# A change to a kernel

A Trainium2 kernel in raw Bass. Each change is traced through the code before it is run; then its result is given, and at the end why.

## The inputs

From the reference program:

~~~python
kernel_name = 'mk_seq_postln_d1_jaxref_r4_00a8a4'
_drawn_inputs = setup_inputs
def setup_inputs(seed: int=0):
    np.random.seed(seed)
    _w = jnp.asarray
    def _L0_attn_setup():
        import jax, jax.numpy as jnp
        import numpy as np
        import math
        D_MODEL = 1024
        NUM_HEADS = 32
        NUM_KV_HEADS = 8
        HEAD_DIM = D_MODEL // NUM_HEADS
        GROUP = NUM_HEADS // NUM_KV_HEADS
        SEQ_LEN = 512
        BATCH = 2
        ROPE_THETA = 10000.0
        def apply_rope(x, start_pos=0):
            b, h, s, hd = x.shape
            inv_freq = 1.0 / ROPE_THETA ** (jnp.arange(0, hd, 2, dtype=jnp.float32) / hd)
            pos = jnp.arange(start_pos, start_pos + s, dtype=jnp.float32)
            ang = pos[:, None] * inv_freq[None, :]
            cos = jnp.cos(ang).astype(x.dtype)
            sin = jnp.sin(ang).astype(x.dtype)
            xr = x[..., 0::2]
            xi = x[..., 1::2]
            out_r = xr * cos - xi * sin
            out_i = xr * sin + xi * cos
            return jnp.stack([out_r, out_i], axis=-1).reshape(b, h, s, hd)
        key = jax.random.key(seed)
        ks = jax.random.split(key, 5)
        qkv_dim = HEAD_DIM * (NUM_HEADS + 2 * NUM_KV_HEADS)
        scale = 1.0 / math.sqrt(D_MODEL)
        return {'x': jax.random.normal(ks[0], (BATCH, SEQ_LEN, D_MODEL), jnp.float32), 'w_qkv': jax.random.normal(ks[1], (qkv_dim, D_MODEL), jnp.float32) * scale, 'b_qkv': jax.random.normal(ks[2], (qkv_dim,), jnp.float32) * 0.01, 'w_o': jax.random.normal(ks[3], (D_MODEL, D_MODEL), jnp.float32) * scale, 'b_o': jax.random.normal(ks[4], (D_MODEL,), jnp.float32) * 0.01}
    _L0_attn_in = _L0_attn_setup()
    def _L0_ffn_setup():
        import jax, jax.numpy as jnp
        import numpy as np
        B, L, H, Dh, M = (4, 512, 16, 64, 256)
        D = H * Dh
        key = jax.random.key(seed)
        kx, ku, kd, kp = jax.random.split(key, 4)
        x = jax.random.normal(kx, (B, L, D), dtype=jnp.float32)
        up = jax.random.normal(ku, (H, Dh, M), dtype=jnp.float32)
        down = jax.random.normal(kd, (H, M, Dh), dtype=jnp.float32)
        perm = jax.random.permutation(kp, D)
        return {'x': x, 'up': up, 'down': down, 'perm': perm}
    _L0_ffn_in = _L0_ffn_setup()
    _d = {'L0_attn_x': _L0_attn_in['x'], 'L0_attn_w_qkv': _L0_attn_in['w_qkv'], 'L0_attn_b_qkv': _L0_attn_in['b_qkv'], 'L0_attn_w_o': _L0_attn_in['w_o'], 'L0_attn_b_o': _L0_attn_in['b_o'], 'L0_ffn_up': _L0_ffn_in['up'], 'L0_ffn_down': _L0_ffn_in['down'], 'L0_ffn_perm': _L0_ffn_in['perm']}
    _x0 = _d['L0_attn_x']
    _d['L0_attn_x'] = jax.random.normal(jax.random.fold_in(jax.random.key(seed), 1), (2, 2048, 1024), dtype=_x0.dtype)
    del _x0
    return _d
def setup_inputs(seed=0):
    import zlib
    import numpy as np
    out = dict(_drawn_inputs(seed))
    spreads = {}
    factors = {'L0_attn_b_qkv': 4.73, 'L0_attn_b_o': 5.895}
    for name, (base, spread) in spreads.items():
        noise = np.random.default_rng([zlib.crc32(name.encode()), seed]).standard_normal(out[name].shape)
        drawn = base * np.exp(spread * noise) if base else spread * noise
        out[name] = jnp.asarray(drawn.astype(out[name].dtype))
    for name, factor in factors.items():
        out[name] = (out[name] * factor).astype(out[name].dtype)
    return out
~~~

## The kernel

This version passes the check below. Parts that the changes do not touch are left out, as marked.

~~~python
from contextlib import ExitStack
import concourse.bass as bass
import numpy as np
from concourse import mybir
from concourse.alu_op_type import AluOpType as ALU
F32 = mybir.dt.float32
F32R = mybir.dt.float32r
I32 = mybir.dt.int32
U32 = mybir.dt.uint32
ACT = mybir.ActivationFunctionType
AX = mybir.AxisListType
P = 128
B, S, D = 2, 2048, 1024
T = B * S
H, KV, HD = 32, 8, 32
HALF = HD // 2
CH = 512
NCH = T // CH
CPB = S // CH
KT = D // P
NKV = KV * HD
QK_PAIRS = (H + KV) * HALF // P
HPT = P // HALF
EPS = 1e-5
LOWEST = -3.0e38
FH, FD, FM = 16, 64, 256
DMA = 16
def ds(start, size):
    return bass.ds(start, size)
def wait_apart(eng, sem, value, passed):
    eng.wait_ge(sem, value)
    eng.sem_inc(passed, 1)
def project(nc, x_chunks, wqkvT, bias_qk, bias_v, cos, sin, qk_halves, v_keys):
    with ExitStack() as ctx:
        def sb(name, shape, dt):
            return ctx.enter_context(nc.sbuf_tensor(name, shape, dt))
        def sem(name):
            return ctx.enter_context(nc.semaphore(name))
# ... lines 39 to 54 left out
        ps_qk = ctx.enter_context(nc.psum_tensor("ps_qk", [P, 2, 2, CH], F32))
        ps_v = ctx.enter_context(nc.psum_tensor("ps_v", [P, 2, CH], F32))
# ... lines 57 to 80 left out
        def _(sp):
            def load_x(c):
                sp.dma_start(x_in[:, :, :], x_chunks[ds(c, 1)].rearrange("c (k p) t -> p (c k) t", p=P)).then_inc(x_loaded, DMA)
# ... lines 84 to 91 left out
            sp.sem_inc(qk_stored, 4 * DMA)
            for i in range(2):
                sp.sem_inc(v_stored[i], DMA)
            for it in range(ITER):
                for u in range(2):
                    c = it * 2 + u
                    tok = (c % CPB) * CH
                    sp.wait_ge(rope_mul, c * QK_PAIRS + 2)
                    sp.dma_start(trig[:, 0, :], cos[:, ds(tok, CH)]).then_inc(trig_loaded, DMA)
                    sp.dma_start(trig[:, 1, :], sin[:, ds(tok, CH)]).then_inc(trig_loaded, DMA)
                    sp.wait_ge(x_split, c + 1)
                    load_x((c + 1) % NCH)
                    for j in range(QK_PAIRS):
                        sp.wait_ge(rope_lo, c * QK_PAIRS + j + 2)
                        for v in range(4):
                            sp.dma_start(qk_halves[ds(c // CPB, 1), j * HPT:(j + 1) * HPT, v, :, ds(tok, CH)]
                                         .rearrange("b h i t -> (b h) i t"),
                                         halves[:, v, :].bitcast(F32)).then_inc(qk_stored, DMA)
                    for t in range(CH // P):
                        sp.wait_ge(v_added, c * 4 + t + 5)
                        sp.dma_start(v_keys[ds(c // CPB, 1), :, :, ds((c % CPB) * 4 + t, 1), :]
                                     .rearrange("b g p k d -> p (b g) (k d)"),
                                     v_out[:, t % 2, :].rearrange("p (g d) -> p g d", d=HD)).then_inc(v_stored[t % 2], DMA)
# ... lines 115 to 119 left out
        def _(act):
            def split_w(n):
                act.wait_ge(w_loaded[n % 2], DMA * (n // 2 + 1))
                act.activation(w_hi[:, rows_of(n), cols_of(n)], w_in[:, n % 2, :, :], ACT.Copy).then_inc(w_hi_done, 1)
            def split_x(c, u):
                act.wait_ge(x_loaded, (c + 1) * DMA)
                act.wait_ge(v_ready, c * 2)
                act.activation(x_hi[:, u, :, :], x_in[:, :, :], ACT.Copy).then_inc(x_hi_done, 1)
# ... lines 128 to 130 left out
            act.activation(x_hi[:, 0, :, :], x_in[:, :, :], ACT.Copy).then_inc(x_hi_done, 1)
            for n in range(2, 2 * NB):
                split_w(n)
            for it in range(ITER):
                for u in range(2):
                    c = it * 2 + u
                    for j in range(QK_PAIRS):
# ... lines 138 to 142 left out
                        act.activation(halves[:, 0:2, :], rot, ACT.Copy).then_inc(rope_hi, 1)
        @block.gpsimd
        def _(pool):
            pool.sem_inc(rope_lo, 1)
            for it in range(ITER):
                for u in range(2):
                    for j in range(QK_PAIRS):
                        n = (it * 2 + u) * QK_PAIRS + j
                        pool.wait_ge(rope_mul, n + 3)
                        pool.tensor_tensor(prod[:, 0, :], prod[:, 0, :], prod[:, 2, :], ALU.subtract).then_inc(rope_sum, 1)
                        pool.tensor_tensor(prod[:, 1, :], prod[:, 1, :], prod[:, 3, :], ALU.add).then_inc(rope_sum, 1)
# ... lines 154 to 156 left out
        def _(dve):
            dve.sem_inc(rope_mul, 2)
            dve.sem_inc(v_added, 4)
# ... lines 160 to 172 left out
            for it in range(ITER):
                for u in range(2):
                    c = it * 2 + u
                    for j in range(QK_PAIRS):
# ... lines 177 to 183 left out
                        for k, (part, table) in enumerate(((0, 0), (1, 0), (1, 1), (0, 1))):
                            ins = dve.scalar_tensor_tensor(
                                out=prod[:, k, :], in0=ps_qk[:, j % 2 if u == 0 else (j + QK_PAIRS) % 2, part, :],
                                scalar=bqk[:, 2 * j + part:2 * j + part + 1], in1=trig[:, table, :],
                                op0=ALU.add, op1=ALU.mult)
                        ins.then_inc(rope_mul, 1)
                    for t in range(CH // P):
# ... lines 191 to 193 left out
                        dve.tensor_tensor(v_out[:, t % 2, :], ps_v[:, t // 2, (t % 2) * NKV:(t % 2 + 1) * NKV],
                                          bv[:, :], ALU.add).then_inc(v_added, 1)
        @block.tensor
        def _(pe):
            pe.sem_inc(v_ready, 2)
            for it in range(ITER):
                for u in range(2):
                    c = it * 2 + u
                    pe.wait_ge(x_split, c + 1)
                    for j in range(QK_PAIRS):
                        n = c * QK_PAIRS + j
                        pe.wait_ge(w_split, 2 * (j + 1))
                        pe.wait_ge(rope_mul, n + 1)
                        for part in range(2):
                            cols = slice((2 * j + part) * P, (2 * j + part + 1) * P)
                            terms = [(w, x, k) for k in range(KT) for w, x in ((w_hi, x_hi), (w_hi, x_lo), (w_lo, x_hi))]
                            for i, (w, x, k) in enumerate(terms):
                                ins = pe.matmul(ps_qk[:, j % 2 if u == 0 else (j + QK_PAIRS) % 2, part, :], w[:, k, cols], x[:, u, k, :],
                                                start=(i == 0), stop=(i == len(terms) - 1))
                        ins.then_inc(qk_ready, 1)
                    pe.wait_ge(w_split, 2 * NB)
                    for t in range(CH // P):
                        if t % 2 == 0:
                            pe.wait_ge(v_added, c * 4 + t + 2)
                        cols = slice(2 * QK_PAIRS * P, NW)
                        terms = [(w, x, k) for k in range(KT) for w, x in ((w_hi, x_hi), (w_lo, x_hi), (w_hi, x_lo))]
                        for i, (w, x, k) in enumerate(terms):
                            ins = pe.matmul(ps_v[:, t // 2, (t % 2) * NKV:(t % 2 + 1) * NKV],
                                            x[:, u, k, t * P:(t + 1) * P], w[:, k, cols],
                                            start=(i == 0), stop=(i == len(terms) - 1))
# ... lines 224 to 245 stand in the diff
    return units + [("rows", CPB - 1)]
# ... lines 247 to 303 stand in the diff
        inverses_out = sem("inverses_out")
        wo_index_in = sem("wo_index_in")
        wo_gathered = sem("wo_gathered")
        wo_turned = sem("wo_turned")
        wo_hi_done = sem("wo_hi_done")
# ... lines 309 to 439 stand in the diff
                w = min(CH, (t + 1) * P - g * CH)
                if g == t * P // CH:
                    wait_apart(dve, m_ready, p * NUNIT + n + 1, dve_passed)
                    dve.tensor_tensor_reduce(scratch[:, n % MB, 0:w], ps_m[:, n % MB, 0:w], causal[:, CH - w:CH], 1.0, LOWEST,
                                             ALU.add, ALU.max, part_max[:, j, t, g:g + 1]).then_inc(m_used, 1)
# ... lines 445 to 451 stand in the diff
                dve.wait_ge(m_used, p * NUNIT + n + 1 + MB)
                dve.tensor_reduce(neg_max[:, :, :], part_max[:, :, c * TPC:(c + 1) * TPC, :], AX.X, ALU.max, negate=True).then_inc(max_step, 1)
                dve.wait_ge(max_step, done + 1)
                dve.tensor_copy(max_halves[:, 0, :, :], neg_max[:, :, :]).then_inc(max_step, 1)
                dve.wait_ge(max_step, done + 2)
# ... lines 457 to 503 stand in the diff
                    pe.wait_ge(wo_split, i - 3)
                for t in range(CH // P):
# ... lines 506 to 556 stand in the diff
    def __init__(self, nc, ctx, ones, number, added, ahead):
        def sem(name):
            return ctx.enter_context(nc.semaphore(f"{name}_{number}"))
        self.ones, self.added, self.ahead = ones, added, ahead
        self.squares = ctx.enter_context(nc.sbuf_tensor(f"norm_squares_{number}", [P, KT, CH], F32))
        self.total = ctx.enter_context(nc.sbuf_tensor(f"norm_total_{number}", [P, 2, CH], F32))
        self.mean = ctx.enter_context(nc.sbuf_tensor(f"norm_mean_{number}", [P, CH], F32))
        self.root = ctx.enter_context(nc.sbuf_tensor(f"norm_root_{number}", [P, CH], F32))
        self.eps = ctx.enter_context(nc.sbuf_tensor(f"norm_eps_{number}", [P, 1], F32))
        self.psum = ctx.enter_context(nc.psum_tensor(f"norm_psum_{number}", [P, 2, CH], F32))
        self.tallied = sem("norm_tallied")
        self.summed = sem("norm_summed")
        self.centred = sem("norm_centred")
        self.squared = sem("norm_squared")
        self.rooted = sem("norm_rooted")
        self.scaled = sem("norm_scaled")
    def start_pe(self, pe):
        pe.sem_inc(self.summed, 2)
    def start_dve(self, dve):
        dve.sem_inc(self.scaled, 1)
    def add(self, pool, n, i, tile, src):
        total = self.total[:, i, :]
        before = n * 2 * (KT - 1) + i * (KT - 1) + tile - 1
        if tile == 1:
            pool.wait_ge(self.summed, 2 * n + 1 + i)
            pool.tensor_tensor(total, src[:, 0, :], src[:, 1, :], ALU.add).then_inc(self.tallied, 1)
        else:
            pool.wait_ge(self.tallied, before)
            pool.tensor_tensor(total, total, src[:, tile, :], ALU.add).then_inc(self.tallied, 1)
    def pool_z(self, pool, n, z, tiles):
        for tile in tiles:
            pool.wait_ge(self.added, n * KT + tile + 1 + self.ahead)
            self.add(pool, n, 0, tile, z)
    def pool_squares(self, pool, n):
        for tile in range(1, KT):
            pool.wait_ge(self.squared, n * NPIECE + tile // PIECE + 1)
            self.add(pool, n, 1, tile, self.squares)
    def pe(self, pe, n, i):
        pe.wait_ge(self.tallied, (n * 2 + i + 1) * (KT - 1))
        pe.matmul(self.psum[:, i, :], self.ones, self.total[:, i, :], start=True, stop=True).then_inc(self.summed, 1)
    def pe_squares(self, pe, n):
        for tile in range(KT):
            pe.wait_ge(self.squared, n * NPIECE + tile // PIECE + 1)
            ins = pe.matmul(self.psum[:, 1, :], self.ones, self.squares[:, tile, :], start=(tile == 0), stop=(tile == KT - 1))
        ins.then_inc(self.summed, 1)
    def piece(self, z, i):
        return z[:, i * PIECE:(i + 1) * PIECE, :]
    def dve_centre(self, dve, n, z):
        dve.wait_ge(self.summed, n * 2 + 3)
        dve.tensor_scalar(self.mean[:, :], self.psum[:, 0, :], 1.0 / D, None, ALU.mult).then_inc(self.centred, 1)
# ... lines 607 to 613 left out
    def act_root(self, act, n):
        act.wait_ge(self.summed, n * 2 + 4)
        act.wait_ge(self.scaled, n * (NPIECE + 1) + 1)
        act.activation(self.root[:, :], self.psum[:, 1, :], ACT.Sqrt, bias=self.eps[:, :], scale=1.0 / D).then_inc(self.rooted, 1)
    def dve_invert(self, dve, n):
        dve.wait_ge(self.rooted, n + 1)
        dve.reciprocal(self.root[:, :], self.root[:, :]).then_inc(self.scaled, 1)
# ... lines 621 to 626 left out
def chunks(eng, chunk, slots, before, after):
    for c in range(before):
        chunk(c, c % slots, c, True)
    assert (NCH - before - after) % slots == 0
    for it in range((NCH - before - after) // slots):
        for u in range(slots):
            chunk(it * slots + u + before, (u + before) % slots, before, True)
    for c in range(NCH - after, NCH):
        chunk(c, c % slots, before, c < NCH - 1)
ZS = 3
def mix(nc, x_chunks, att_o, att_l, att_inv, w_hi, w_lo, bias_o, perm, x1_hi, x1_lo):
    with ExitStack() as ctx:
        def sb(name, shape, dt):
            return ctx.enter_context(nc.sbuf_tensor(name, shape, dt))
        def sem(name):
            return ctx.enter_context(nc.semaphore(name))
# ... lines 643 to 650 left out
        rows = sb("rows3", [P, KT], I32)
        ones = sb("ones3", [P, P], F32)
        ps = ctx.enter_context(nc.psum_tensor("ps3", [P, 4, CH], F32))
# ... lines 654 to 656 left out
        sums_in = sem("sums_in3")
        inverted = sem("inverted3")
# ... lines 659 to 676 left out
        norm = Norm(nc, ctx, ones[:, :], 1, tile_used, 4)
        sums = norm.mean[:, :]
        block = ctx.enter_context(nc.Block())
        @block.sync
        def _(sp):
            def att_source(c, tiles):
                return att_o[ds(c // CPB, 1), tiles.start * P // HD:tiles.stop * P // HD, :, ds((c % CPB) * CH, CH)] \
                    .rearrange("b (k h) d t -> (b h d) k t", h=P // HD)
            def inv_source(c, k):
                return att_inv[ds(c // CPB, 1), k * P // HD:(k + 1) * P // HD, ds((c % CPB) * CH, CH)] \
                    .rearrange("b h t -> (b h) t").unsqueeze(1).to_broadcast([P // HD, HD, CH])
            def load_att(c):
                sp.dma_start(att[:, :, :], att_source(c, slice(0, KT))).then_inc(att_loaded, DMA)
# ... lines 690 to 693 left out
            def store(c, slot):
                for done, x1, src, stored in ((x_hi_done, x1_hi, x_hi[:, :, :].bitcast(F32), hi_stored),
# ... lines 696 to 724 left out
        def _(act):
# ... lines 726 to 749 left out
        def _(pool):
# ... lines 751 to 779 left out
        def _(dve):
# ... lines 781 to 838 left out
        def _(pe):
# ... lines 840 to 842 left out
            def chunk(c, slot, past, more):
                for m in range(KT):
                    pe.wait_ge(tile_used, c * KT + m + 1)
                    for k in range(KT):
                        if m == 0:
                            pe.wait_ge(a_split, c * KT + k + 1)
                        for i, (w, a) in enumerate(((w_hi, a_hi), (w_hi, a_lo), (w_lo, a_hi))):
                            ins = pe.matmul(ps[:, m % 4, :], w[:, k, m * P:(m + 1) * P], a[:, k, :],
# ... lines 851 to 862 left out
def feed(nc, x1_hi, x1_lo, perm, up, down, eye_pair, out):
    with ExitStack() as ctx:
        def sb(name, shape, dt):
            return ctx.enter_context(nc.sbuf_tensor(name, shape, dt))
        def sem(name):
            return ctx.enter_context(nc.semaphore(name))
        MT = FM // P
        NP2 = FH // 2
        GROUPS = 4
# ... lines 872 to 880 left out
        rows = sb("rows4", [P, KT], I32)
        ones = sb("ones4", [P, P], F32)
        ps_u = ctx.enter_context(nc.psum_tensor("ps_u", [P, 2, MT, CH], F32))
        ps_d = ctx.enter_context(nc.psum_tensor("ps_d", [P, 2, CH], F32))
# ... lines 885 to 905 left out
        def heads(g):
            return slice(g * HPG, (g + 1) * HPG)
        @block.sync
        def _(sp):
            def load(c, slot, groups=range(GROUPS)):
                for g in groups:
                    for half, src in enumerate((x1_hi, x1_lo)):
                        sp.dma_start(t_st[half * FD:(half + 1) * FD, slot, heads(g), :].bitcast(F32),
                                     src[ds(c, 1), heads(g).start * FD:heads(g).stop * FD, :]
                                     .rearrange("c (h d) t -> d (c h) t", d=FD)).then_inc(t_loaded[slot][g], DMA)
# ... lines 916 to 930 left out
        def _(act):
# ... lines 932 to 956 left out
        def _(pool):
# ... lines 958 to 989 left out
        def _(dve):
# ... lines 991 to 1024 left out
        def _(pe):
            pe.sem_inc(down_ready, 2)
            norm.start_pe(pe)
            def down_pair(c, i, slot):
# ... lines 1029 to 1033 left out
                for m in range(MT):
                    for half in range(2):
                        h = 2 * i + half
                        ins = pe.matmul(ps_d[half * FD:(half + 1) * FD, i % 2, :], w_dn[:, h, m, :], act_out[:, h % 4, m, :],
                                        start=False, stop=(m == MT - 1), skip_group_check=True)
                ins.then_inc(down_ready, 1)
            def chunk(c, slot, past, more):
                for h in range(FH):
# ... lines 1042 to 1046 left out
                    for m in range(MT):
                        for i, w in enumerate((up_hi, up_lo)):
                            ins = pe.matmul(ps_u[:, h % 2, m, :], w[:, h, m * P:(m + 1) * P], t_st[:, slot, h, :], start=(i == 0), stop=(i == 1))
# ... lines 1050 to 1066 left out
def build(nc, arrays, phases=4):
# ... lines 1068 to 1074 left out
    qk_halves = kept("qk_halves", [B, H + KV, 4, HALF, S])
    v_keys = kept("v_keys", [B, KV, P, S // P, HD])
    att_o = kept("att_o", [B, H, HD, S])
    att_l = kept("att_l", [B, H, S])
# ... lines 1079 to 1091 left out
def host_layout(L0_attn_x, L0_attn_w_qkv, L0_attn_b_qkv, L0_attn_w_o, L0_attn_b_o, L0_ffn_up, L0_ffn_down, L0_ffn_perm):
    c = np.ascontiguousarray
    rows = np.arange((H + KV) * HD).reshape(QK_PAIRS, HPT, HALF, 2).transpose(0, 3, 1, 2).reshape(-1)
    perm = np.asarray(L0_ffn_perm)
    order = np.concatenate([rows, np.arange((H + KV) * HD, (H + 2 * KV) * HD)])
# ... lines 1097 to 1123 left out
~~~

## The check

Each version is built for the chip and then run in the instruction-level simulator with its race detector on. The run must end, and the outputs must be finite and agree with the reference within bounds. A version can fail by a data race, a semaphore race, a deadlock, NaN or inf, wrong values, a read of memory that it has not written, or a refusal by the build. The simulator fills memory that was never written with NaN and refuses most reads of bytes that still belong to an earlier tile. The race detector takes semaphore waits and drains, with what follows from them, as order. Queue order serves between TensorE's matmuls and transposes, except in the row-tile case below; on another engine it does not order a compute instruction's write after an earlier compute instruction's read, whatever the distance. It also counts as data races, when nothing orders them, two engines on one PSUM bank and 32-partition quadrant, reads included; two matmuls from different row tiles of one tiling mode into one bank and quadrant; and two Pool instructions in which different Q7 cores both read or both write the same 16 partitions, the cores being counted from each operand's start partition. A wait on an engine's compute instruction covers its earlier compute instructions. Most reads of SBUF or PSUM bytes last written under another tensor's name are refused, padding included.

## Change 1, to the kernel above

~~~diff
--- before.py
+++ after.py
@@ -224,22 +224,24 @@
                         if t % 2 == 1:
                             ins.then_inc(v_ready, 1)
 QT = S // P
-SLOTS = 2
-NPAIR = B * H // 2
+NQ = B * KV
+GRP = H // KV
 STEPS = [(c, kt) for c in range(CPB) for kt in range((c + 1) * CH // P)]
 NSTEP = len(STEPS)
+TOTAL = NQ * NSTEP
 CHUNK_END = [STEPS.index((c, (c + 1) * CH // P - 1)) + 1 for c in range(CPB)]
 ROWS = 3 * HD
-RING = 4
-OB, MB = 1, 3
+RING = 5
+MB = 2
 TPC = CH // P
 ROWS_AFTER = 5
-LEAD = 17
+LEAD = 20
 LAG = 2
+SUM_LAG = 4
 def units_of_maxima():
     units = []
     for c in range(CPB):
-        mine = [(j, t, g) for t in range(c * TPC, (c + 1) * TPC) for g in range(c + 1) for j in range(2)]
+        mine = [(j, t, g) for t in range(c * TPC, (c + 1) * TPC) for g in range(c + 1) for j in range(GRP)]
         if c:
             mine.insert(ROWS_AFTER, ("rows", c - 1))
         units += mine
@@ -247,57 +249,75 @@
 UNITS = units_of_maxima()
 NUNIT = len(UNITS)
 assert NUNIT % MB == 0
-def units_before(step):
+def units_before(place):
     width = [CH - max(kt * P - c * CH, 0) for c, kt in STEPS]
     width = width[LEAD:] + width[:LEAD]
-    return NUNIT if step == NSTEP else (NUNIT - 1) * sum(width[:step]) // sum(width[:-1])
+    return NUNIT if place == NSTEP else (NUNIT - 1) * sum(width[:place]) // sum(width[:-1])
 EARLY = units_before(NSTEP - LEAD)
-def units_at(step):
-    own = range(units_before(NSTEP - LEAD + step), units_before(NSTEP - LEAD + step + 1)) if step < LEAD else ()
-    nxt = range(units_before(step - LEAD), units_before(step - LEAD + 1)) if step >= LEAD else ()
-    return own, nxt
-BETWEEN = {0: (0, 0, 0, 0), 1: (0, 0, 0, 1), 2: (0, 1, 0, 1), 3: (1, 1, 0, 1), 4: (1, 1, 1, 1)}
-EARLY_ROWS = [c for c in range(CPB) if UNITS.index(("rows", c)) < EARLY]
+def units_at(x):
+    p, step = divmod(x, NSTEP)
+    if step < LEAD:
+        return p, range(units_before(NSTEP - LEAD + step), units_before(NSTEP - LEAD + step + 1))
+    if p + 1 < NQ:
+        return p + 1, range(units_before(step - LEAD), units_before(step - LEAD + 1))
+    return p, range(0)
+def step_of_rows(p, c):
+    n = UNITS.index(("rows", c))
+    return next((x for x in range(max(p - 1, 0) * NSTEP, TOTAL) if units_at(x)[0] == p and n in units_at(x)[1]), -1)
+def place(x):
+    p, step = divmod(x, NSTEP)
+    c, kt = STEPS[step]
+    return p, c, kt, max(kt * P - c * CH, 0)
+def ends_chunk(x):
+    return 0 <= x < TOTAL and x % NSTEP + 1 in CHUNK_END
 def attend(nc, qk_halves, v_keys, identity, w_o, perm, wo_hi, wo_lo, att_o, att_l, att_inv):
     with ExitStack() as ctx:
         def sb(name, shape, dt):
             return ctx.enter_context(nc.sbuf_tensor(name, shape, dt))
         def sem(name):
             return ctx.enter_context(nc.semaphore(name))
-        q_st = sb("q_st", [P, SLOTS, 2, S], F32R)
-        k_st = sb("k_st", [P, SLOTS, S], F32R)
-        v_st = sb("v_st", [P, SLOTS, QT, 2 * HD], F32)
-        probs = sb("probs", [P, RING, 2, CH], F32)
+        q_st = sb("q_st", [P, CPB, GRP, CH], F32R)
+        k_st = sb("k_st", [P, 2, S], F32R)
+        v_st = sb("v_st", [P, 2, QT, HD], F32)
+        probs = sb("probs", [P, RING, GRP, CH], F32)
+        pairs = sb("pairs", [P, 2, GRP, CH], F32)
         o_sb = sb("o_sb", [P, 2, CH], F32)
+        l_sb = sb("l_sb", [P, 2, CH], F32)
+        ones = sb("ones", [P, HD], F32)
         ident = sb("ident", [P, P], F32)
         causal = sb("causal", [P, CH], F32)
         scratch = sb("scratch", [P, MB, CH], F32)
-        part_max = sb("part_max", [P, 2, QT, CPB], F32)
-        neg_max = sb("neg_max", [P, 2, TPC], F32)
-        max_halves = sb("max_halves", [P, 2, 2, TPC], F32R)
-        max_rows = sb("max_rows", [2 * 2 * TPC, P], F32R)
+        part_max = sb("part_max", [P, GRP, QT, CPB], F32)
+        neg_max = sb("neg_max", [P, GRP, TPC], F32)
+        max_halves = sb("max_halves", [P, 2, GRP, TPC], F32R)
+        max_rows = sb("max_rows", [2 * GRP * TPC, P], F32R)
         sums = sb("sums", [P, CH], F32)
         wo_rows = sb("wo_rows", [P, KT], I32)
-        wo_in = sb("wo_in", [P, KT, D], F32)
+        wo_in = probs[:, 0:4, :, :].rearrange("p r h c -> p (r h c)").rearrange("p (k d) -> p k d", k=KT)
         ps_s = ctx.enter_context(nc.psum_tensor("ps_s", [P, 2, 2, CH], F32))
-        ps_o = ctx.enter_context(nc.psum_tensor("ps_o", [P, OB, CH], F32))
+        ps_o = ctx.enter_context(nc.psum_tensor("ps_o", [P, CH], F32))
+        ps_l = ctx.enter_context(nc.psum_tensor("ps_l", [P, CH], F32))
         ps_m = ctx.enter_context(nc.psum_tensor("ps_m", [P, MB, CH], F32))
         causal_ready = sem("causal_ready")
         ones_ready = sem("ones_ready")
         ident_in = sem("ident_in")
-        loaded = [sem(f"loaded{i}") for i in range(SLOTS)]
+        q_loaded = [sem(f"q_loaded{c}") for c in range(CPB)]
+        kv_loaded = [sem(f"kv_loaded{i}") for i in range(2)]
         s_ready = sem("s_ready")
         exp_done = sem("exp_done")
         masked = sem("masked")
         pv_done = sem("pv_done")
+        added = sem("added")
+        summed = sem("summed")
         o_copied = sem("o_copied")
+        l_copied = sem("l_copied")
         o_stored = [sem(f"o_stored{i}") for i in range(2)]
+        l_stored = [sem(f"l_stored{i}") for i in range(2)]
         m_ready = sem("m_ready")
         m_used = sem("m_used")
         max_step = sem("max_step")
         rows_loaded = sem("rows_loaded")
         dve_passed = sem("dve_passed")
-        pool_passed = sem("pool_passed")
         block = ctx.enter_context(nc.Block())
         sums_in = sem("sums_in")
         inverted = sem("inverted")
@@ -309,131 +329,155 @@
         wo_split = sem("wo_split")
         WO_BANKS = [(k, m) for k in range(KT) for m in range(0, D, CH)]
         NDIAG = CPB * TPC
-        LOADS = 7
-        ROW_LOADS = 4
-        def stages(eng, stage):
-            for it in range(NPAIR // 2 - 1):
-                for s in range(SLOTS):
-                    stage(it, s, True)
-            stage(NPAIR // 2 - 1, 0, True, invert=True)
-            stage(NPAIR // 2 - 1, 1, False)
+        Q_LOADS, KV_LOADS, ROW_LOADS = 2, 3, 2
+        def diagonals_to(x):
+            p, step = divmod(x, NSTEP)
+            return p * NDIAG + sum(kt * P >= c * CH for c, kt in STEPS[:step + 1])
         @block.sync
         def _(sp):
-            def where(it, s):
-                return it // KV, it % KV, (it % KV) * 4 + 2 * s
-            def load(it, s):
-                b, g, h = where(it, s)
-                head = qk_halves[ds(b, 1), ds(g + H, 1)].rearrange("b h v i t -> (b h v i) t")
-                sp.dma_start(k_st[0:2 * HD, s, :].bitcast(F32), head).then_inc(loaded[s], DMA)
-                sp.dma_start(k_st[2 * HD:3 * HD, s, :].bitcast(F32), head[0:HD, :]).then_inc(loaded[s], DMA)
-                for j in range(2):
-                    head = qk_halves[ds(b, 1), ds(h + j, 1)].rearrange("b h v i t -> (b h v i) t")
-                    sp.dma_start(q_st[0:HD, s, j, :].bitcast(F32), head[0:HD, :]).then_inc(loaded[s], DMA)
-                    sp.dma_start(q_st[HD:3 * HD, s, j, :].bitcast(F32), head).then_inc(loaded[s], DMA)
-                sp.dma_start(v_st[:, s, :, 0:HD], v_keys[ds(b, 1), ds(g, 1)].rearrange("b g p k d -> (b g p) k d")).then_inc(loaded[s], DMA)
-            def load_rows(p, s, c):
+            def load_q(p, c):
+                b, g = divmod(p, KV)
+                heads = qk_halves[b, g * GRP:(g + 1) * GRP, :, :, c * CH:(c + 1) * CH]
+                sp.dma_start(q_st[0:HD, c, :, :].bitcast(F32), heads[:, 0:2].rearrange("h v i t -> (v i) h t")).then_inc(q_loaded[c], DMA)
+                sp.dma_start(q_st[HD:ROWS, c, :, :].bitcast(F32), heads.rearrange("h v i t -> (v i) h t")).then_inc(q_loaded[c], DMA)
+            def load_kv(p):
+                b, g = divmod(p, KV)
+                head = qk_halves[b, g + H].rearrange("v i t -> (v i) t")
+                sp.dma_start(k_st[0:2 * HD, p % 2, :].bitcast(F32), head).then_inc(kv_loaded[p % 2], DMA)
+                sp.dma_start(k_st[2 * HD:ROWS, p % 2, :].bitcast(F32), head[0:HD, :]).then_inc(kv_loaded[p % 2], DMA)
+                sp.dma_start(v_st[:, p % 2, :, :], v_keys[b, g]).then_inc(kv_loaded[p % 2], DMA)
+            def load_rows(p, c):
                 sp.wait_ge(m_used, p * NUNIT + UNITS.index(("rows", c)) + 1 + MB)
                 for half in range(2):
-                    for j in range(2):
-                        first = (2 * half + j) * TPC
-                        sp.dma_start(q_st[ROWS + half:ROWS + half + 1, s, j, c * CH:(c + 1) * CH].rearrange("a (t q) -> a t q", q=P).bitcast(F32),
-                                     max_rows[first:first + TPC, :].bitcast(F32)).then_inc(rows_loaded, DMA)
-            def store_o(it, s, p, c):
-                b, _, h = where(it, s)
-                sp.wait_ge(o_copied, p * CPB + c + 1 + OB)
-                for j in range(2):
-                    first = 2 * HD * j
-                    sp.dma_start(att_o[ds(b, 1), ds(h + j, 1), :, c * CH:(c + 1) * CH].rearrange("b h d t -> (b h d) t"),
-                                 o_sb[first:first + HD, c % 2, :]).then_inc(o_stored[c % 2], DMA)
-                    sp.dma_start(att_l[ds(b, 1), ds(h + j, 1), c * CH:(c + 1) * CH].rearrange("b h t -> (b h) t"),
-                                 o_sb[first + HD:first + HD + 1, c % 2, :]).then_inc(o_stored[c % 2], DMA)
+                    first = half * GRP * TPC
+                    sp.dma_start(q_st[ROWS + half:ROWS + half + 1, c, :, :].rearrange("a h (t q) -> a (h t) q", q=P).bitcast(F32),
+                                 max_rows[first:first + GRP * TPC, :].bitcast(F32)).then_inc(rows_loaded, DMA)
+            def store_o(x):
+                p, c, _, _ = place(x)
+                b, g = divmod(p, KV)
+                n = p * CPB + c
+                sp.wait_ge(o_copied, n + 1)
+                sp.dma_start(att_o[b, g * GRP:(g + 1) * GRP, :, c * CH:(c + 1) * CH].rearrange("h d t -> (h d) t"),
+                             o_sb[:, n % 2, :]).then_inc(o_stored[n % 2], DMA)
+            def store_l(x):
+                p, c, _, _ = place(x)
+                b, g = divmod(p, KV)
+                n = p * CPB + c
+                sp.wait_ge(l_copied, n + 1)
+                sp.dma_start(att_l[b, g * GRP:(g + 1) * GRP, c * CH:(c + 1) * CH], l_sb[0:P:HD, n % 2, :]).then_inc(l_stored[n % 2], DMA)
             sp.dma_start(wo_rows[:, :], perm).then_inc(wo_index_in, DMA)
+            load_kv(0)
+            load_q(0, 0)
             sp.dma_start(ident[:, :], identity).then_inc(ident_in, DMA)
-            for i in range(2):
-                sp.sem_inc(o_stored[i], 4 * DMA)
-            sp.sem_inc(rows_loaded, ROW_LOADS * DMA)
-            load(0, 0)
-            for c in EARLY_ROWS:
-                load_rows(0, 0, c)
-            def stage(it, s, more, invert=False):
-                p = it * 2 + s
-                late = [c for c in range(CPB) if c not in EARLY_ROWS]
-                load_rows(p, s, late[0])
-                if more:
-                    sp.wait_ge(pv_done, p * NSTEP + RING)
-                    load(*((it, 1) if s == 0 else (it + 1, 0)))
-                if invert:
+            for c in range(1, CPB):
+                load_q(0, c)
+            for c in range(CPB):
+                if step_of_rows(0, c) < 0:
+                    load_rows(0, c)
+            for x in range(TOTAL + SUM_LAG + 1):
+                p, step = divmod(x, NSTEP)
+                if x < TOTAL and step == 2 and p + 1 < NQ:
+                    if p:
+                        sp.wait_ge(pv_done, p * NSTEP)
+                    load_kv(p + 1)
+                if ends_chunk(x - 1) and (x - 1) // NSTEP + 1 < NQ:
+                    sp.wait_ge(s_ready, 2 * x)
+                    load_q((x - 1) // NSTEP + 1, place(x - 1)[1])
+                for q in (p, p + 1):
+                    for c in range(CPB):
+                        if q < NQ and x and step_of_rows(q, c) == x - 1:
+                            load_rows(q, c)
+                if ends_chunk(x - LAG - 1):
+                    store_o(x - LAG - 1)
+                if ends_chunk(x - SUM_LAG - 1):
+                    store_l(x - SUM_LAG - 1)
+                if x == TOTAL // 2 + 10:
                     for i in range(2):
-                        sp.wait_ge(o_stored[i], 4 * DMA * (NPAIR // B * CPB // 2 + 1))
+                        sp.wait_ge(l_stored[i], DMA * (NQ // B * CPB // 2))
                     sp.dma_start(sums[:, :], att_l[0].rearrange("h (q t) -> (h q) t", t=CH)).then_inc(sums_in, DMA)
-                store_o(it, s, p, 0)
-                store_o(it, s, p, 1)
-                for c in late[1:]:
-                    load_rows(p, s, c)
-                for c in EARLY_ROWS[:1] if more else ():
-                    load_rows(p + 1, 1 - s, c)
-                store_o(it, s, p, 2)
-                for c in EARLY_ROWS[1:] if more else ():
-                    load_rows(p + 1, 1 - s, c)
-                if invert:
+                if x == TOTAL // 2 + 24:
                     sp.wait_ge(inverted, 1)
                     sp.dma_start(att_inv[0].rearrange("h (q t) -> (h q) t", t=CH), sums[:, :]).then_inc(inverses_out, DMA)
-                store_o(it, s, p, 3)
-            stages(sp, stage)
             for i in range(2):
-                sp.wait_ge(o_stored[i], 4 * DMA * (NPAIR * CPB // 2 + 1))
+                sp.wait_ge(o_stored[i], DMA * (NQ * CPB // 2))
+                sp.wait_ge(l_stored[i], DMA * (NQ * CPB // 2))
             sp.wait_ge(inverses_out, DMA)
         @block.scalar
         def _(act):
-            act.sem_inc(exp_done, 2)
-            act.sem_inc(o_copied, OB)
             for i, (k, m) in enumerate(WO_BANKS):
                 act.wait_ge(wo_turned, i + 1)
                 act.activation(wo_hi[:, k, m:m + CH], ps_s[:, i // 2 % 2, i % 2, :], ACT.Copy).then_inc(wo_hi_done, 1)
-            def copy_o(p, c):
-                act.wait_ge(pv_done, p * NSTEP + CHUNK_END[c] + RING)
-                act.wait_ge(o_stored[c % 2], (p * 2 + c // 2 + 1) * 4 * DMA)
-                act.activation(o_sb[:, c % 2, :], ps_o[:, c % OB, :], ACT.Copy).then_inc(o_copied, 1)
-            def stage(it, s, more, invert=False):
-                p = it * 2 + s
-                for n, (c, kt) in enumerate(STEPS):
-                    off = max(kt * P - c * CH, 0)
-                    act.wait_ge(s_ready, p * NSTEP + n + 1)
-                    act.wait_ge(pv_done, p * NSTEP + n + 1)
-                    act.activation(probs[:, n % RING, :, off:CH], ps_s[:, n % 2, :, off:CH], ACT.Exp,
+            def exps(x):
+                off = place(x)[3]
+                if x >= RING:
+                    act.wait_ge(pv_done, x - RING + 1)
+                    act.wait_ge(added, 2 * ((x - RING) // 2 + 1))
+                for i in range(2):
+                    act.wait_ge(s_ready, 2 * x + i + 1)
+                    act.activation(probs[:, x % RING, 2 * i:2 * i + 2, off:CH], ps_s[:, i, :, off:CH], ACT.Exp,
                                    scale=HD ** -0.5).then_inc(exp_done, 1)
-                    if c and kt == 0:
-                        copy_o(p, c - 1)
-                copy_o(p, CPB - 1)
-            stages(act, stage)
+            def copy_o(x):
+                n = x // NSTEP * CPB + place(x)[1]
+                act.wait_ge(pv_done, x + 1)
+                if n >= 2:
+                    act.wait_ge(o_stored[n % 2], n // 2 * DMA)
+                act.activation(o_sb[:, n % 2, :], ps_o[:, :], ACT.Copy).then_inc(o_copied, 1)
+            def copy_l(x):
+                n = x // NSTEP * CPB + place(x)[1]
+                act.wait_ge(summed, x // 2 + 1)
+                if n >= 2:
+                    act.wait_ge(l_stored[n % 2], n // 2 * DMA)
+                act.activation(l_sb[:, n % 2, :], ps_l[:, :], ACT.Copy).then_inc(l_copied, 1)
+            for x in range(TOTAL + SUM_LAG):
+                if x < TOTAL:
+                    exps(x)
+                if ends_chunk(x - LAG):
+                    copy_o(x - LAG)
+                if ends_chunk(x - SUM_LAG + 1):
+                    copy_l(x - SUM_LAG + 1)
         @block.gpsimd
         def _(pool):
-            def stage(it, s, more, invert=False):
-                p = it * 2 + s
-                for n, (c, kt) in enumerate(STEPS):
-                    off = kt * P - c * CH
-                    if off >= 0:
-                        wait_apart(pool, exp_done, p * NSTEP + n + 3, pool_passed)
-                        diagonal = probs[:, n % RING, :, off:off + P]
-                        pool.affine_select(out=diagonal, in_=diagonal, compare_op=ALU.is_ge, fill=0.0, base=0,
-                                           pattern=[[0, 2], [1, P]], channel_multiplier=-1).then_inc(masked, 1)
             pool.memset(causal[:, :], 0.0).then_inc(causal_ready, 1)
             pool.wait_ge(causal_ready, 1)
             pool.affine_select(out=causal[:, CH - P:CH], in_=causal[:, CH - P:CH], compare_op=ALU.is_ge, fill=LOWEST,
                                base=0, pattern=[[-1, P]], channel_multiplier=1).then_inc(causal_ready, 1)
+            pool.memset(ones[:, :], 1.0).then_inc(causal_ready, 1)
             pool.wait_ge(wo_index_in, DMA)
-            pool.wait_ge(loaded[0], LOADS * DMA)
+            pool.wait_ge(kv_loaded[0], KV_LOADS * DMA)
+            pool.wait_ge(q_loaded[0], Q_LOADS * DMA)
             for k in range(KT):
                 pool.indirect_dma_start(wo_in[:, k, :], None, w_o,
                                         bass.IndirectOffsetOnAxis(ap=wo_rows[:, k:k + 1].bitcast(U32), axis=0)).then_inc(wo_gathered, DMA)
-            stages(pool, stage)
+            def mask(x):
+                off = place(x)[3]
+                pool.wait_ge(exp_done, 2 * x + 2)
+                diagonal = probs[:, x % RING, :, off:off + P]
+                pool.affine_select(out=diagonal, in_=diagonal, compare_op=ALU.is_ge, fill=0.0, base=0,
+                                   pattern=[[0, GRP], [1, P]], channel_multiplier=-1).then_inc(masked, 1)
+            def add_pair(x):
+                _, c, kt, off = place(x)
+                first = place(x - 1)[3]
+                pool.wait_ge(exp_done, 2 * x + 2)
+                if kt * P >= c * CH:
+                    pool.wait_ge(masked, diagonals_to(x))
+                if x >= 5:
+                    pool.wait_ge(summed, x // 2 - 1)
+                if first < off:
+                    pool.tensor_copy(pairs[:, x // 2 % 2, :, first:off], probs[:, (x - 1) % RING, :, first:off])
+                for i in range(2):
+                    heads = slice(2 * i, 2 * i + 2)
+                    pool.tensor_tensor(pairs[:, x // 2 % 2, heads, off:CH], probs[:, (x - 1) % RING, heads, off:CH],
+                                       probs[:, x % RING, heads, off:CH], ALU.add).then_inc(added, 1)
+            for x in range(TOTAL):
+                _, c, kt, _ = place(x)
+                if kt * P >= c * CH:
+                    mask(x)
+                if x % 2 == 1:
+                    add_pair(x)
         @block.vector
         def _(dve):
-            dve.sem_inc(m_used, MB)
             dve.memset(part_max[:, :, :, :], LOWEST)
-            dve.memset(k_st[ROWS:ROWS + 2, :, :].bitcast(F32), 1.0)
-            dve.memset(v_st[:, :, :, HD:2 * HD], 1.0).then_inc(ones_ready, 1)
-            dve.wait_ge(ones_ready, 1)
+            dve.memset(k_st[ROWS:ROWS + 2, :, :].bitcast(F32), 1.0).then_inc(ones_ready, 1)
             dve.wait_ge(causal_ready, 2)
             def unit(p, n):
                 j, t, g = UNITS[n]
@@ -445,7 +489,7 @@
                 else:
                     dve.wait_ge(m_ready, p * NUNIT + n + 1)
                     dve.tensor_reduce(part_max[:, j, t, g:g + 1], ps_m[:, n % MB, 0:w], AX.X, ALU.max).then_inc(m_used, 1)
-                if n + 1 < NUNIT and (j, t, g) == (1, (c := t // TPC) * TPC + TPC - 1, c):
+                if n + 1 < NUNIT and (j, t, g) == (GRP - 1, (c := t // TPC) * TPC + TPC - 1, c):
                     finish(p, c, n)
             def finish(p, c, n):
                 done = (p * CPB + c) * 3
@@ -457,47 +501,80 @@
                 dve.tensor_tensor(max_halves[:, 1, :, :], neg_max[:, :, :], max_halves[:, 0, :, :].bitcast(F32),
                                   ALU.subtract).then_inc(max_step, 1)
             def rows(p, n):
-                dve.wait_ge(rows_loaded, ROW_LOADS * DMA * (p * CPB + UNITS[n][1] + 1))
+                before = p * CPB + UNITS[n][1]
+                if before:
+                    dve.wait_ge(rows_loaded, ROW_LOADS * DMA * before)
                 dve.wait_ge(m_ready, p * NUNIT + n + 1)
-                dve.tensor_copy(max_rows[:, :], ps_m[0:4 * TPC, n % MB, 0:P]).then_inc(m_used, 1)
+                dve.tensor_copy(max_rows[:, :], ps_m[0:2 * GRP * TPC, n % MB, 0:P]).then_inc(m_used, 1)
             def maxima(p, ns):
                 for n in ns:
                     (rows if UNITS[n][0] == "rows" else unit)(p, n)
+            dve.sem_inc(m_used, MB)
             maxima(0, range(EARLY))
             for i, (k, m) in enumerate(WO_BANKS):
                 dve.wait_ge(wo_hi_done, i + 1)
                 dve.tensor_tensor(wo_lo[:, k, m:m + CH], ps_s[:, i // 2 % 2, i % 2, :], wo_hi[:, k, m:m + CH].bitcast(F32),
                                   ALU.subtract).then_inc(wo_split, 1)
-            def stage(it, s, more, invert=False):
-                p = it * 2 + s
-                for step in range(NSTEP):
-                    own, nxt = units_at(step)
-                    maxima(p, own)
-                    if more:
-                        maxima(p + 1, nxt)
-                    if invert and step == NSTEP // 2:
-                        dve.wait_ge(sums_in, DMA)
-                        dve.reciprocal(sums[:, :], sums[:, :]).then_inc(inverted, 1)
-            stages(dve, stage)
+            for x in range(TOTAL):
+                maxima(*units_at(x))
+                if x == TOTAL // 2 + 16:
+                    dve.wait_ge(sums_in, DMA)
+                    dve.reciprocal(sums[:, :], sums[:, :]).then_inc(inverted, 1)
         @block.tensor
         def _(pe):
-            def unit(p, s, n):
+            def unit(p, n):
                 pe.wait_ge(m_used, p * NUNIT + n + 1)
                 if UNITS[n][0] == "rows":
                     pe.wait_ge(max_step, (p * CPB + UNITS[n][1]) * 3 + 3)
-                    pe.transpose(ps_m[0:4 * TPC, n % MB, 0:P], max_halves[:, :, :, :].rearrange("p a j t -> p (a j t)").bitcast(F32),
+                    pe.transpose(ps_m[0:2 * GRP * TPC, n % MB, 0:P], max_halves[:, :, :, :].rearrange("p a j t -> p (a j t)").bitcast(F32),
                                  ident[:, :]).then_inc(m_ready, 1)
                 else:
                     j, t, g = UNITS[n]
+                    c = t // TPC
+                    if (j, t % TPC, g) == (0, 0, 0):
+                        pe.wait_ge(q_loaded[c], (p + 1) * Q_LOADS * DMA)
+                        if c == 0:
+                            pe.wait_ge(kv_loaded[p % 2], (p // 2 + 1) * KV_LOADS * DMA)
                     w = min(CH, (t + 1) * P - g * CH)
-                    pe.matmul(ps_m[:, n % MB, 0:w], q_st[0:ROWS, s, j, t * P:(t + 1) * P],
-                              k_st[0:ROWS, s, g * CH:g * CH + w], start=True, stop=True).then_inc(m_ready, 1)
-            pe.sem_inc(pv_done, RING)
+                    pe.matmul(ps_m[:, n % MB, 0:w], q_st[0:ROWS, c, j, t % TPC * P:(t % TPC + 1) * P],
+                              k_st[0:ROWS, p % 2, g * CH:g * CH + w], start=True, stop=True).then_inc(m_ready, 1)
+            def scores(x, j):
+                p, c, kt, off = place(x)
+                if j % 2 == 0:
+                    if j == 0 and kt == 0:
+                        pe.wait_ge(rows_loaded, (p * CPB + c + 1) * ROW_LOADS * DMA)
+                    if x:
+                        pe.wait_ge(exp_done, 2 * (x - 1) + j // 2 + 1)
+                ins = pe.matmul(ps_s[:, j // 2, j % 2, off:CH], k_st[0:ROWS + 2, p % 2, kt * P:(kt + 1) * P],
+                                q_st[0:ROWS + 2, c, j, off:CH], start=True, stop=True)
+                if j % 2 == 1:
+                    ins.then_inc(s_ready, 1)
+            def values(x):
+                p, c, kt, off = place(x)
+                if kt == 0 and x:
+                    pe.wait_ge(o_copied, p * CPB + c)
+                pe.wait_ge(exp_done, 2 * x + 2)
+                if kt * P >= c * CH:
+                    pe.wait_ge(masked, diagonals_to(x))
+                for j in range(GRP):
+                    ins = pe.matmul(ps_o[j * HD:(j + 1) * HD, off:CH], v_st[:, p % 2, kt, :], probs[:, x % RING, j, off:CH],
+                                    start=(kt == 0), stop=ends_chunk(x), skip_group_check=True)
+                ins.then_inc(pv_done, 1)
+            def pair_sums(x):
+                p, c, kt, _ = place(x)
+                off = place(x - 1)[3]
+                if kt == 1 and x > 1:
+                    pe.wait_ge(l_copied, p * CPB + c)
+                pe.wait_ge(added, 2 * (x // 2 + 1))
+                for j in range(GRP):
+                    ins = pe.matmul(ps_l[j * HD:(j + 1) * HD, off:CH], ones[:, :], pairs[:, x // 2 % 2, j, off:CH],
+                                    start=(kt == 1), stop=ends_chunk(x), skip_group_check=True)
+                ins.then_inc(summed, 1)
             pe.wait_ge(ident_in, DMA)
             pe.wait_ge(ones_ready, 1)
-            pe.wait_ge(loaded[0], LOADS * DMA)
+            pe.wait_ge(causal_ready, 3)
             for n in range(EARLY):
-                unit(0, 0, n)
+                unit(0, n)
             pe.wait_ge(wo_gathered, KT * DMA)
             for i, (k, m) in enumerate(WO_BANKS):
                 if i >= 4:
@@ -506,51 +583,19 @@
                     ins = pe.transpose(ps_s[:, i // 2 % 2, i % 2, t * P:(t + 1) * P], wo_in[:, m // P + t, k * P:(k + 1) * P], ident[:, :])
                 ins.then_inc(wo_turned, 1)
             pe.wait_ge(wo_split, len(WO_BANKS))
-            def stage(it, s, more, invert=False):
-                p = it * 2 + s
-                def scores(n, j):
-                    c, kt = STEPS[n]
-                    off = max(kt * P - c * CH, 0)
-                    if j == 0:
-                        if kt == 0:
-                            pe.wait_ge(rows_loaded, (p * CPB + c + 2) * ROW_LOADS * DMA)
-                        pe.wait_ge(exp_done, p * NSTEP + n + 1)
-                    ins = pe.matmul(ps_s[:, n % 2, j, off:CH], k_st[0:ROWS + 2, s, kt * P:(kt + 1) * P],
-                                    q_st[0:ROWS + 2, s, j, c * CH + off:(c + 1) * CH], start=True, stop=True)
-                    if j == 1:
-                        ins.then_inc(s_ready, 1)
-                def values(n, j):
-                    c, kt = STEPS[n]
-                    off = max(kt * P - c * CH, 0)
-                    if j == 0:
-                        if kt == 0:
-                            pe.wait_ge(o_copied, p * CPB + c + 1)
-                        pe.wait_ge(exp_done, p * NSTEP + n + 3)
-                        if kt * P >= c * CH:
-                            pe.wait_ge(masked, p * NDIAG + sum(b * P >= a * CH for a, b in STEPS[:n + 1]))
-                    ins = pe.matmul(ps_o[2 * HD * j:2 * HD * (j + 1), c % OB, off:CH], v_st[:, s, kt, :],
-                                    probs[:, n % RING, j, off:CH], start=(kt == 0), stop=(n + 1 in CHUNK_END),
-                                    skip_group_check=True)
-                    if j == 1:
-                        ins.then_inc(pv_done, 1)
-                for n in range(NSTEP + LAG):
-                    units = []
-                    if n < NSTEP:
-                        own, nxt = units_at(n)
-                        units = [(p, s, m) for m in own] + [(p + 1, 1 - s, m) for m in nxt if more]
-                    if n == LEAD and more:
-                        pe.wait_ge(loaded[1 - s], (it + 1 if s == 0 else it + 2) * LOADS * DMA)
-                    for slot, after in enumerate(BETWEEN[min(len(units), 4)]):
-                        if n < NSTEP and slot < 2:
-                            scores(n, slot)
-                        if n >= LAG and slot >= 2:
-                            values(n - LAG, slot - 2)
-                        for which in units[:after]:
-                            unit(*which)
-                        units = units[after:]
-                    for which in units:
-                        unit(*which)
-            stages(pe, stage)
+            for x in range(TOTAL + SUM_LAG):
+                p, ns = units_at(x) if x < TOTAL else (0, range(0))
+                done = 0
+                for j in range(GRP if x < TOTAL else 0):
+                    scores(x, j)
+                    upto = -(-len(ns) * (j + 1) // GRP)
+                    for n in ns[done:upto]:
+                        unit(p, n)
+                    done = upto
+                if 0 <= x - LAG < TOTAL:
+                    values(x - LAG)
+                if x - SUM_LAG + 1 > 0 and (x - SUM_LAG + 1) % 2 == 1:
+                    pair_sums(x - SUM_LAG + 1)
 PIECE = 2
 NPIECE = KT // PIECE
 class Norm:
~~~

### Trace

1. Hunks in order.
- Constants: `RING` 5, `MB` 2, `LEAD` 20, `SUM_LAG` 4, four heads per unit group (`GRP`). `units_at` now takes a global step and returns one `(p, range)`.
- Tensors: `q_st`, `v_st` and `probs` reshaped; `pairs`, `l_sb`, `ones`, `ps_l` new; `wo_in` becomes a view of `probs`.
- Semaphores: `q_loaded[4]`, `kv_loaded[2]`, `added`, `summed`, `l_copied`, `l_stored[2]` new.
- SP: loads, row loads and stores rescheduled over `range(TOTAL + SUM_LAG + 1)`.
- ACT: two exps per step, `copy_o`, `copy_l`. Pool: `ones`, `mask`, `add_pair`.
- DVE: `v_st` memset and `wait_ge(ones_ready, 1)` gone, `m_used` seed moved. PE: `scores`, `values`, `pair_sums`.

2. Space. PSUM: `ps_s` 4 banks, `ps_o` 1, `ps_l` 1, `ps_m` 2, which is 8. SBUF: `probs` goes from 16 to 40 KiB, `pairs` +16, `l_sb` +4, `v_st` -4, `scratch` -2, `wo_in` -32, about +7 KiB net. The visible tensors with 64 KiB for `wo_hi`/`wo_lo` come near 192 KiB, under about 208.

3. Unit counts. Chunks hold 16, 32, 48 and 64 units, plus 4 rows units: `NUNIT` = 164, divisible by 2. Step widths sum to 17408; without the last rotated one, 16896. `EARLY` = 163*8704//16896 = 83. The rows units stand at 21, 54, 103 and 163. For p=0, rows 0 and 1 are early, `step_of_rows` gives -1, and the prelude loads them. Unit 103 falls in step 5, unit 163 in step 19; their scores start at steps 12 and 24. SP loads them at 6 and 20.

4. `ps_m` with two banks. PE waits `m_used >= p*NUNIT + n + 1`; the seed is 2, so unit n needs unit n-2 consumed. It is the same bank, so no overlap. `scratch` slots repeat two units apart, ordered through `m_used`, PE and `m_ready`.

5. Does the removed DVE wait on `ones_ready` expose `part_max`, memset and then written by the first unit? PE waits `ones_ready >= 1` before unit 0, and that increment stands on a DVE memset after the `part_max` one. DVE then waits `m_ready >= 1`. The chain orders both writes.

6. q loads. `load_q(p+1, c)` waits `s_ready >= 2*x` after chunk c ends, which covers all scores of the chunk and the earlier units on PE. For c=3, the load is issued at x=40 after scores(39); unit 98 of p=1 falls at step 4, so x=44. For c=2 it is issued at 24 and unit 49 falls near 31. PE waits `q_loaded[c] >= (p+1)*32`, and the next load starts only after that wait has passed, so no increments mix. Rows 96:98 are separate partitions, and their DMA follows the maxima of the new q.

7. kv loads. At step 2 of p, `load_kv(p+1)` overwrites the slot of p-1 after `pv_done >= 40p`. values(40p-1) is PE iteration 40p+1, earlier than SP's 40p+2. k reads of p-1 precede it on PE. The slot's count `(p//2+1)*48` matches three DMAs per use.

8. Layout. `q_st[0:32]` gets hi and `q_st[32:96]` hi, lo; `k_st` gets hi, lo, hi, giving the same three products. `max_halves` has 2*4*4 = 32 columns; the transpose writes 32 rows; half takes 16 rows in (h t) order, matching `"a h (t q) -> a (h t) q"`, whose strides 512 and 128 merge.

9. `ps_s`. scores(x,0) waits `exp_done >= 2x-1`, that is half 0 of x-1; scores(x,2) waits 2x. ACT reads banks 2i and 2i+1 only after `s_ready >= 2x+i+1`. At x=0, PE has waited `wo_split` 16, so both readers of the wo banks are finished.

10. `wo_in` over `probs`. Slots 0:4 hold 8192 elements, which is KT*D. Exp(0) waits `s_ready`, raised by a PE matmul after all wo transposes, and TensorE matmuls complete in order. It is the same tensor name, so no refusal of stale bytes.

11. `probs` ring. exp(5) waits `pv_done >= 1` and `added >= 2`; exp(7) overwrites step 2 and waits `added >= 4`, the pair (2,3). exp(10) waits `added >= 6`. Every reader of a slot is covered. Mask counts: `diagonals_to(x)` is p*16 plus diagonals so far; one increment each.

12. Pairs. Chunk ends 4, 12, 24 and 40 are even, so a pair never crosses a chunk. The copy fills first:off and the adds fill off:CH. x=5 reuses slot 0 after `summed >= 1`, which is pair_sums(1) at PE iteration 4; x=7 needs 2, from iteration 6. The copy carries no increment, but the later adds do and a wait on them covers it. Each Pool core keeps its own partitions.

13. Deadlock around PE. Iteration 6 runs scores(6), which needs exp(5); exp(5) needs values(0) and pair 1. pair_sums(3) needs add_pair(3), which has no `summed` wait. values(4) at iteration 6 waits `o_copied >= 1`; copy_o(3) follows exps(5) on ACT and needs values(3), PE iteration 5. pair_sums(5) at iteration 8 waits `l_copied >= 1`; copy_l(3) follows exps(6). Every wait reaches backwards. SP iteration x needs nothing later than PE iteration x-1.

14. Are `ps_o` and `ps_l` legal and rightly accumulated? Each head writes 32 partitions at 0, 32, 64 or 96, with K=128. The Trainium skill's TensorE page allows output starts at 0/32/64/96 and reports a 4×4 packing. Its PSUM page clears written bits by bank and written quadrant, so the four `start=True` matmuls are independent. First steps have off 0 and cover all columns. All share one row tile. The builder's own view of start 96 is not printed. ACT reads each bank only after the chunk's last matmul, and PE re-enters after the copy.

15. Stores. `l_sb[0:P:HD]` takes partitions 0, 32, 64, 96 through dim 0, where `ones` made every row of a quadrant the sum. Slots wait for n//2*16, so one store per semaphore is in flight. At x=330 SP waits 256, reached by n=30 and n=31; store 32 could start only after copy 32 had waited for 256, so it cannot stand in. DVE inverts at 336, SP writes back at 344. Last trip: pair_sums(639) at 642, copy_l at 642, store_l at 644, all inside their ranges; the final waits are 512 = 32*16.

16. `causal_ready`: DVE needs 2 and PE 3, all increments from Pool in order; `ones` is written before PE's 3. `part_max` is rewritten by p+1 only after the max reduce, behind the `max_step` wait.

17. No fault was found. The riskiest new access is the `probs` slot reuse with two readers, closed by `act.wait_ge(added, 2 * ((x - RING) // 2 + 1))` beside the `pv_done` wait. What remains is chiefly a build rule on output partition 96 or the strided partition source. The forecast is a pass.

Verdict before the run: it passes the check (chance of passing: 80 in 100).

### Result

The version passed the check. It also gave the right result on a Trainium2 chip.

## Why change 1 passed

A near version failed with a data race:

~~~text
RaceCondition: Single-core race (core 0)
WRITE(att_l) without proper synchronization with prior op WRITE(att_l) that updates l_stored1 to 512, but this WRITE only waited on l_stored1 >= 496. Both are SDMA packets (numbered per (queue, engine) ring, over the whole run, in the order their producers registered them): prior is packets on HWDGE queue of SP (qSPDynamicHW) engines 0,1,2,3 (#666 on engine 0); current is packets on HWDGE queue of SP (qSPDynamicHW) engines 0,1,2,3 (#667 on engine 0): same ring (engine 0), but no packet from #666 up to (not including) #667 carries DMB or WB, and a bit on the later packet itself orders nothing b [cut]
[cut]
~~~

From that version to this one:

~~~diff
--- before.py
+++ after.py
@@ -399,5 +399,4 @@
                     sp.wait_ge(inverted, 1)
                     sp.dma_start(att_inv[0].rearrange("h (q t) -> (h q) t", t=CH), sums[:, :]).then_inc(inverses_out, DMA)
-            store_l(TOTAL - 1)
             for i in range(2):
                 sp.wait_ge(o_stored[i], DMA * (NQ * CPB // 2))
~~~

The fragile place is the tail of the `att_l` stores. `copy_l` and `store_l` run behind the scores, so SP needs extra trips. The loop `for x in range(TOTAL + SUM_LAG + 1)` ends at x = 644, where `ends_chunk(x - SUM_LAG - 1)` tests 639. The loop itself therefore issues `store_l(639)`, which is n = 63, slot 1. That is the 32nd store on `l_stored[1]`, and it brings the semaphore to 512, the value the closing wait expects.

The near version differs only by `store_l(TOTAL - 1)` after the loop. That call stores n = 63 again to the same `att_l` bytes. Its `l_copied` wait was already met, and the strongest `l_stored[1]` value behind it is 31 × 16 = 496, from the wait in `copy_l`. The message says this: the prior write takes `l_stored1` to 512, while the second waited only on 496.

Both stores read the same `l_sb` slot, so equal bytes are likely; a chip run of the near version is not run.

The deciding rule comes from the message and from the Trainium skill's DMA page: sharing a queue or ring does not order two DMAs' writes; a wait on the full completion count does. In this version each `att_l` region is stored once.

The trace in hindsight. Step 15 decided it. It follows the last trip through pair_sums(639) at 642, `copy_l` at 642 and `store_l` at 644, and matches 32*16 = 512 with one store in flight per semaphore, which is the place where the near version broke. The recounts agree: `EARLY` 83, rows units at 21, 54, 103 and 163, `NUNIT` 164, and `added` waits of 2, 4 and 6. Step 2's total near 192 KiB rests on the unprinted sizes of `wo_hi` and `wo_lo`. Step 14 left the builder's view of output partition 96 open, and step 17 added the strided `l_sb` source; the build and the chip run settle both.

To carry over. When a store is delayed behind its producer in an unrolled loop, evaluate its condition on the last trips and count stores per slot against the final wait. A repeated DMA to the same DRAM bytes must be ordered after the earlier one's completion, as by a wait for its full completion count; being on the same queue is not enough.
